# A change to a kernel

A Trainium2 kernel in raw Bass. Each change is traced through the code before it is run; then its result is given, and at the end why.

## The inputs

From the reference program:

~~~python
kernel_name = 'mk_flamingo_gated_d4_seqx_r8_32d3bf'
~~~

The reference program's inputs, by name, type and shape:

~~~text
x: float32 [8, 128, 512]
ctx_4096: float32 [8, 128, 512]
mask_BxSxS2_bk0: bool [8, 128, 128]
mask_1x1xSxS2_ff0: float32 [1, 1, 128, 128]
g_xattn: float32 [4]
g_ffn: float32 [4]
L0_xattn_Wq: float32 [512, 512]
L0_xattn_Wk: float32 [512, 128]
L0_xattn_Wv: float32 [512, 128]
L0_xattn_Wo: float32 [512, 512]
L0_ffn_A: float32 [8, 16, 512]
L0_ffn_B: float32 [8, 512, 16]
L0_ffn_Wr: float32 [8, 512]
L0_ffn_br: float32 [8]
L1_xattn_position_bias: float32 [32, 128, 128]
L1_xattn_ln_weight: float32 [512]
L1_xattn_w_q: float32 [4096, 512]
L1_xattn_w_k: float32 [4096, 512]
L1_xattn_w_v: float32 [4096, 512]
L1_xattn_w_out: float32 [512, 4096]
L1_ffn_W_base: float32 [512, 512]
L1_ffn_gate_W: float32 [8, 512]
L1_ffn_A: float32 [8, 8, 512]
L1_ffn_B: float32 [8, 512, 8]
L2_xattn_q_proj_w: float32 [4096, 512]
L2_xattn_k_proj_w: float32 [1024, 512]
L2_xattn_v_proj_w: float32 [1024, 512]
L2_xattn_o_proj_w: float32 [512, 4096]
L2_xattn_q_norm_w: float32 [128]
L2_xattn_k_norm_w: float32 [128]
L2_ffn_gate_w: float32 [1376, 512]
L2_ffn_up_w: float32 [1376, 512]
L2_ffn_down_w: float32 [512, 1376]
L2_ffn_gate_a: float32 [16, 512]
L2_ffn_gate_b: float32 [1376, 16]
L2_ffn_up_a: float32 [16, 512]
L2_ffn_up_b: float32 [1376, 16]
L2_ffn_down_a: float32 [16, 1376]
L2_ffn_down_b: float32 [512, 16]
L3_xattn_Wq: float32 [512, 4096]
L3_xattn_Wk: float32 [512, 512]
L3_xattn_Wv: float32 [512, 512]
L3_xattn_Wo: float32 [4096, 512]
L3_ffn_qweight: int32 [512, 384]
L3_ffn_weight_scale: float32 [512, 1]
L3_ffn_weight_zero_point: float32 [512, 1]
L3_ffn_bias: float32 [512]
~~~

## The kernel

This version passes the check below. Parts that the changes do not touch are left out, as marked.

~~~python
from contextlib import ExitStack
import numpy as np
import concourse.bass as bass
from concourse import mybir
F32 = mybir.dt.float32
F32R = mybir.dt.float32r
I32 = mybir.dt.int32
U8 = mybir.dt.uint8
U32 = mybir.dt.uint32
ALU = mybir.AluOpType
ACT = mybir.ActivationFunctionType
AX_X = mybir.AxisListType.X
P = 128
B = 8
D = 512
# ... lines 16 to 24 left out
EARLY = {"L0": 0, "L1": 5, "L2": 8, "L3": 8}
class Attention:
    def __init__(self, name, heads, units, period):
        self.name = name
        self.heads = heads
        self.U = units
        self.NU = heads * units
        self.period = period
        self.nb = 1 if name == "L0" else B // units
# ... lines 34 to 40 stand in the diff
        self.rstd = {}
        self.evac = {}
        self.order = []
        self.prologue()
        for i in range(self.steps):
# ... lines 46 to 48 left out
            if self.has_O(i):
                u = i - self.lag_o
                for b in self.batches(u):
                    self.tile[(u, b)] = len(self.tile) + 1
                if u % self.U == self.U - 1:
                    self.order.append(("o", u // self.U))
# ... lines 55 to 71 left out
    def prologue(self):
        both, tiles = range(2), range(B)
        norm = [("ln", 0, b) for b in tiles]
        q = [("q", 0, t) for t in both]
        if self.name == "L0":
# ... lines 77 to 82 left out
        if self.name == "L2":
            v = [("V", 1, b) for b in tiles]
            self.first = [(kind, g, b) for kind, g in (("V", 0), ("K", 0), ("K", 1)) for b in tiles]
# ... lines 86 to 132 left out
    def batches(self, i):
        if self.name == "L0":
            return [i % self.U // 2]
        t = i % self.U
        return list(range(t * self.nb, (t + 1) * self.nb))
# ... lines 138 to 140 left out
    def has_V(self, i):
        return 0 <= i - self.lag_v < self.NU
# ... lines 143 to 147 left out
def at(layer, f, k, it):
    if it is None:
        return f(k)
    grows = f(k + layer.period) - f(k)
    assert all(f(k + n * layer.period) == f(k) + n * grows for n in range(layer.lead()[1]))
    return f(k) + it * grows
# ... lines 154 to 181 left out
        L = ATT[n]
# ... lines 183 to 195 left out
def build(nc, x_in, ctx_t, mask, mask_add, gates, stream, lora_bias, position_bias, ln_weight,
          qk_norm, qweight, q_scale, q_zero, q_bias, out):
    ctx = ExitStack()
    with ctx:
        def sb(name, shape, dt=F32, stack=ctx):
            return stack.enter_context(nc.sbuf_tensor(name, shape, dt))
# ... lines 202 to 223 left out
        ident = sb("ident", [P, P])
# ... lines 225 to 231 left out
        top = sb("top", [P, 2, 4])
        sums = sb("sums", [P, 2, 4])
        inv = sb("inv", [P, 2, 4])
        def attention_buffers(stack, n):
            return {
                "qT": sb(f"qT{n}", [P, 2, TOK], F32, stack),
                "pT": sb(f"pT{n}", [P, 1 if n else 2, D], F32, stack),
                "a_hi": sb(f"a_hi{n}", [P, D], F32R, stack),
                "a_lo": sb(f"a_lo{n}", [P, D], F32R, stack),
            }
        with ExitStack() as st:
            A0 = attention_buffers(st, 0)
            A0["kT"] = sb("kT0", [P, 2, TOK], F32, st)
# ... lines 245 to 251 stand in the diff
            A1 = attention_buffers(st, 1)
            A1["ln_w"] = sb("ln_w", [P, D], F32, st)
            A1["m8"] = sb("m8", [P, B, P // 4], U32, st)
# ... lines 255 to 276 left out
        BUF = [A0, A1, A2, A3]
# ... lines 278 to 297 left out
        J = [bank("proj0"), bank("proj1")]
        S = [bank("score0"), bank("score1")]
        T = bank("turned")
        V = bank("value")
        O = [bank("outp0"), bank("outp1")]
        TV = [T, V]
        KEY_BANKS = [S[1], J[1], J[0], S[0]]
# ... lines 305 to 315 left out
        setup_done = sem("setup_done")
# ... lines 317 to 322 left out
        ln_tiny = sem("ln_tiny")
        ln_y = sem("ln_y")
        def sems(suffix, names):
# ... lines 326 to 332 stand in the diff
        ]
        FS = [
            sems("_F0", "proj low l_turned probs s_exp sx s_turned hm h_hi h_lo outp x_acc tiny"),
            sems("_F1", "proj low l_turned probs s_exp sx s_turned hm h_hi h_lo outp x_acc tiny"),
            sems("_F2", "proj low_hi low_lo silu hid h_hi h_lo dl dl_hi dl_lo outp x_acc"),
# ... lines 338 to 344 stand in the diff
        ADDS = []
        for n in range(4):
            ADDS.append((AS[n]["x_acc"], len(ATT[n].tile)))
            ADDS.append((FS[n]["x_acc"], {0: B, 1: 2 * B, 2: (HIDDEN_TILES + 1) * B, 3: B}[n]))
# ... lines 349 to 351 left out
        def f32(ap):
            return ap.bitcast(F32)
        def tokens(b):
            return slice(b * P, (b + 1) * P)
# ... lines 356 to 362 left out
        def _(sp):
# ... lines 364 to 369 left out
            for b in range(B):
                sp.wait_ge(FS[3]["x_acc"], b + 1)
                sp.dma_start(out[b], x[:, b, :]).then_inc(stored, 16)
            sp.wait_ge(stored, 16 * B)
        @block.gpsimd
# ... lines 375 to 391 stand in the diff
            def split(k, chunk_raw, chunk_hi):
                pool.wait_ge(raw_in[k % RAW], chunk_raw)
                pool.tensor_tensor(w_hi[:, k, :], raw[:, k % RAW, :], zero[:, :].to_broadcast([P, D]),
# ... lines 395 to 397 left out
                pool.tensor_tensor(w_lo[:, k, :], raw[:, k % RAW, :], f32(w_hi[:, k, :]), ALU.subtract)\
# ... lines 399 to 402 left out
            def block_keys(u):
                L, s = ATT[0], AS[0]
                r, b = u // L.U, L.batches(u)[0]
                pool.wait_ge(s["j_out"], L.evac[("k", r, b // 4)])
                if u >= 2:
                    pool.wait_ge(s["scores"], u - 1)
                pool.tensor_tensor(
                    A0["kz"][:, u % 2, :].rearrange("p (e t) -> p e t", e=4),
                    A0["kT"][:, r % 2, tokens(b)].unsqueeze(1).to_broadcast([P, 4, P]),
                    bd[:, u % 2, :].unsqueeze(2).to_broadcast([P, 4, P]), ALU.mult).then_inc(s["kz"], 1)
# ... lines 413 to 415 left out
            for i in range(ATT[0].steps):
                for c in ATT[0].order:
                    if c[0] in "kq" and c[1] and i == c[1] * 16 - (9 if c[0] == "k" else 1):
                        handed[ATT[0].chunk[c]] = i
                    if c[0] == "o" and i == c[1] * 16 + 15 + ATT[0].lag_o:
                        handed[ATT[0].chunk[c]] = i
            late = {}
            for k in range(RING):
                late.setdefault(min(handed.get(k, 0) + 3, ATT[0].NU - 1), []).append(k)
            for u in range(ATT[0].NU):
# ... lines 426 to 432 left out
        def _(pe):
            owed = [0]
            def mm(out_, l, r, start, stop):
                m = pe.matmul(out_, l, r, start=start, stop=stop, skip_group_check=True)
                return m
# ... lines 438 to 442 left out
            def mm3(out_, l, r, start, stop, last=False):
                for n, (a, b) in enumerate(((1, 0), (0, 1), (0, 0))):
                    m = mm(out_, l[a], r[b], start and n == 0, stop and n == 2)
# ... lines 446 to 451 left out
            def acts(which, kt, cols):
                hi, lo = (xt_hi, xt_lo) if which == "x" else (ct_hi, ct_lo)
# ... lines 454 to 496 left out
            def attention(n):
# ... lines 498 to 500 left out
                if n == 0:
                    pe.wait_ge(setup_done, SETUP)
# ... lines 503 to 544 left out
                def q_squares(what_f, k, it):
                    pe.wait_ge(s["sq"], at(L, lambda i: L.rstd[what_f(i)], k, it))
                    bank_ = J[(L.piece[what_f(k)] + 1) % 2][:, :]
# ... lines 548 to 559 left out
                for what in L.first[L.early:]:
                    if what[0] == "ln":
                        if n == 0 and what[2] == 0:
                            pe.wait_ge(s["v_rows"], 2)
# ... lines 564 to 567 left out
                    if what[0] == "w":
# ... lines 569 to 572 left out
                        for nt in range(KT):
                            m = pe.transpose(S[kt % 2][:, tokens(nt)], M3["wn"][:, nt, tokens(kt)], ident[:, :])
# ... lines 575 to 581 left out
                    if what == ("v0", 0, 1):
                        pe.wait_ge(s["j_out"], 2)
                        for b in range(B):
                            m = pe.transpose(TV[b // 4][:, tokens(b % 4)], buf["vT"][:, tokens(b)], ident[:, :])
                        m.then_inc(s["vt"], 1)
                def scores(k, it):
                    h, t = k // L.U, k % L.U
                    kinds = "qk" if n == 1 else "q"
                    pe.wait_ge(s["j_out"], at(L, lambda i: max(
                        L.evac[(kind, i // L.U, L.batches(i)[0] // (B // 2))] for kind in kinds), k, it))
                    if k >= 2:
                        pe.wait_ge(s["seen"] if n in (1, 2) else s["exp"], at(L, lambda i: i - 1, k, it))
                    elif n == 3:
                        pe.wait_ge(FS[3]["wT_lo"], KT)
                    bank_ = S[k % 2]
                    qT = buf["qT"][:, h % 2, :]
                    if n == 0:
                        pe.wait_ge(s["kz"], k + 1)
                        b = L.batches(k)[0]
                        mm(bank_[:, :], qT[:, tokens(b)], buf["kz"][:, k % 2, :], True, True)\
                            .then_inc(s["scores"], 1)
                        return
                    for j, b in enumerate(L.batches(k)):
                        if n == 1:
                            keys = buf["kT"][:, h % 2, tokens(b)]
                        elif n == 2:
                            kv = at(L, lambda i: i // L.U // 4, k, it)
                            keys = buf["kT"][:, kv, tokens(b)] if it is None else \
                                buf["kT"][:, bass.ds(kv, 1), tokens(b)].rearrange("p a k -> p (a k)")
                        else:
                            kv = at(L, lambda i: i // L.U // 8, k, it)
                            keys = buf["kT"][:, kv, b, :] if it is None else \
                                buf["kT"][:, bass.ds(kv, 1), b, :].rearrange("p a k -> p (a k)")
                        w = D // len(L.batches(k))
                        m = mm(bank_[:, j * w:(j + 1) * w], qT[:, tokens(b)], keys, True, True)
                        if b != L.batches(k)[-1]:
                            told(m)
                    m.then_inc(s["scores"], 1)
                def turn(k, it):
                    pe.wait_ge(s["probs"], at(L, lambda i: i + 1, k, it))
                    if k >= 1:
                        pe.wait_ge(s["pT"], at(L, lambda i: i, k, it))
                    for j in range(4):
                        m = pe.transpose(T[:, tokens(j)], probs[:, k % 2, tokens(j)], ident[:, :])
                        if j < 3:
                            told(m)
                    m.then_inc(s["turned"], 1)
                def values(k, it):
# ... lines 630 to 643 stand in the diff
                        return
                    if k >= 1:
                        pe.wait_ge(s["a_hi"], at(L, lambda i: i, k, it))
                        pe.wait_ge(s["a_lo"], at(L, lambda i: i, k, it))
                    h = k // L.U
                    if n == 1:
                        pe.wait_ge(s["j_out"], at(L, lambda i: L.evac[("v", i // L.U // 4, max(L.batches(i)))],
                                               k, it))
                    else:
                        per = 4 if n == 2 else 8
                        pe.wait_ge(s["vc"], at(L, lambda i: i // L.U // per + 1, k, it))
                    for j, b in enumerate(L.batches(k)):
                        for kt in range(L.key_tiles):
                            if n == 1:
                                v = buf["v"][:, b, tokens(h % 4)]
                            elif n == 2:
                                v = buf["vc"][:, b, :]
                            else:
                                v = buf["vc"][:, kt, b, :]
                            m = mm(V[:, tokens(j)], v, buf["pT"][:, 0, tokens(j * L.key_tiles + kt)],
                                   kt == 0, kt == L.key_tiles - 1)
# ... lines 665 to 670 stand in the diff
                    pe.wait_ge(s["a_hi"], at(L, f, k, it))
                    pe.wait_ge(s["a_lo"], at(L, f, k, it))
                    for j, b in enumerate(L.batches(k)):
                        if j not in tiles:
                            continue
                        no = L.tile[(k, b)]
                        if no > 2:
                            pe.wait_ge(s["x_acc"], at(L, lambda i: L.tile[(i, L.batches(i)[j])] - 2, k, it))
                        a = buf["a_hi"][:, tokens(j)], buf["a_lo"][:, tokens(j)]
                        mm3(O[no % 2][:, :], a, ring(c), True, True, last=True).then_inc(s["outp"], 1)
# ... lines 681 to 687 stand in the diff
                    if 1 <= k <= L.NU and n:
                        turn(k - 1, it)
                    for no, (kind, hf, kt, kts) in enumerate(L.parts(k)):
                        if n == 2 and L.has_O(k):
                            output(k - L.lag_o, it, range(2 * no, 2 * no + 2))
                        def what_f(i, kind=kind, hf=hf):
                            return (kind, i // L.U + 1, hf)
# ... lines 695 to 699 left out
                        m = by_feature(dst(what), c, "x" if kind == "q" else "c", hf,
                                       range(kt, kt + kts), last=done)
                        if done:
                            m.then_inc(s["proj"], 1)
                            if hf == 1:
                                owed[0] += 1
                    if 1 <= k <= L.NU and not n:
                        turn(k - 1, it)
                    if L.has_O(k) and not (n == 2 and L.parts(k)):
                        output(k - L.lag_o, it)
                    if L.has_V(k):
                        values(k - L.lag_v, it)
# ... lines 712 to 730 left out
            def mixture(n):
                s, buf, norm = FS[n], MIX[n], 2 * n + 1
                def piece(no, what, t):
# ... lines 734 to 737 left out
                    by_feature((S + J)[no][:, :], c, "x", t, last=True).then_inc(s["proj"], 1)
# ... lines 739 to 753 left out
                if n == 1:
                    cs = [f_chunk(1, ("W", kt)) for kt in range(KT)]
                    for b in range(B):
                        if b >= 2:
                            pe.wait_ge(s["x_acc"], b - 1)
                        by_token(O[b % 2][:, :], cs, "x", b, last=True).then_inc(s["outp"], 1)
# ... lines 760 to 769 left out
                for b in range(B):
                    pe.wait_ge(s["h_hi"], b // 4 + 1)
                    pe.wait_ge(s["h_lo"], b // 4 + 1)
                    if outs + b >= 2:
                        pe.wait_ge(s["x_acc"], outs + b - 1)
                    h = buf["h_hi"][:, tokens(b)], buf["h_lo"][:, tokens(b)]
                    mm3(O[b % 2][:, :], h, ring(c), True, True, last=True).then_inc(s["outp"], 1)
                owed[0] += 1
            def swiglu():
                s, norm = FS[2], 5
                for kind, i in NORM_ORDER[2]:
# ... lines 781 to 784 left out
                    else:
                        c = f_chunk(2, ("A",))
                        wait_norm(norm, (i + 1) * (B // 2))
                        by_feature(S[i][:, :], c, "x", i, last=True).then_inc(s["proj"], 1)
                        owed[0] += i
                pe.wait_ge(AS[3]["j_out"], ATT[3].early)
                for j in range(HIDDEN_TILES + 1):
# ... lines 792 to 823 left out
                    for b in range(B):
                        no = jj * B + b + 1
                        if no > 2:
                            pe.wait_ge(s["x_acc"], no - 2)
                        h = M2["h_hi"][:, jj % 2, tokens(b)], M2["h_lo"][:, jj % 2, tokens(b)]
                        mm3(O[b % 2][:, :], h, ring(d), True, True, last=True).then_inc(s["outp"], 1)
                    owed[0] += 1
                c = f_chunk(2, ("b",))
                for b in range(B):
                    pe.wait_ge(s["dl_hi"], b // 4 + 1)
                    pe.wait_ge(s["dl_lo"], b // 4 + 1)
                    pe.wait_ge(s["x_acc"], HIDDEN_TILES * B + b - 1)
                    dl = M2["dl_hi"][:, tokens(b)], M2["dl_lo"][:, tokens(b)]
                    mm3(O[b % 2][:, :], dl, ring(c), True, True, last=True).then_inc(s["outp"], 1)
                owed[0] += 1
            def quantised():
                s, norm = FS[3], 7
                for i in range(B + 2):
# ... lines 842 to 847 left out
                    if b >= 2:
                        pe.wait_ge(s["x_acc"], b - 1)
# ... lines 850 to 863 left out
        def _(act):
            def copy(dst, src, scale=None):
                if scale is None:
                    return act.activation(dst, src, ACT.Copy)
                return act.activation(dst, src, ACT.Copy, scale=scale)
# ... lines 869 to 872 left out
            def early_out(n, no):
# ... lines 874 to 885 left out
                copy(dst, piece_bank(L, what)).then_inc(s["j_out"], 1)
            def attention(n):
# ... lines 888 to 903 left out
                def leave_bank(what_f, k, it):
# ... lines 905 to 930 left out
                    copy(dst, src, scale).then_inc(s["j_out"], 1)
# ... lines 932 to 938 left out
                for what in L.first[L.early:]:
# ... lines 940 to 942 left out
                    if what[0] == "w":
                        kt = what[2]
                        act.wait_ge(FS[3]["w_turned"], kt + 1)
                        copy(M3["wT_hi"][:, kt, :], S[kt % 2][:, :]).then_inc(FS[3]["wT_hi"], 1)
# ... lines 947 to 957 left out
                    if what == ("v0", 0, 1):
                        act.wait_ge(s["vt"], 1)
                        for t in range(2):
                            copy(buf["v"][:, 4 * t:4 * t + 4, :], TV[t][:, :].rearrange("p (b t) -> p b t", b=4))\
                                .then_inc(s["v_rows"], 1)
                def turned_out(k, it):
                    if 1 <= k <= L.NU:
                        act.wait_ge(s["turned"], at(L, lambda i: i, k, it))
                        copy(buf["pT"][:, (k - 1) % 2 if n == 0 else 0, :], T[:, :]).then_inc(s["pT"], 1)
                def step(k, it):
                    if n:
                        turned_out(k, it)
                    if k < L.NU:
                        act.wait_ge(s["top"], at(L, lambda i: i + 1, k, it))
# ... lines 972 to 975 left out
                        src = S[k % 2] if n in (0, 3) else probs[:, k % 2, :]
                        for j in range(blocks):
                            cols = slice(j * w, (j + 1) * w)
                            e = act.activation(probs[:, k % 2, cols], src[:, cols], ACT.Exp,
                                               bias=top[:, k % 2, j:j + 1], scale=1.0,
# ... lines 981 to 984 left out
                    per = {2: 4 * L.U, 3: 8 * L.U}.get(n, 0)
                    if per and k % per == 1 and k < L.NU:
                        if k > 1:
                            act.wait_ge(s["values"], at(L, lambda i: i - 1, k, it))
                        kv = at(L, lambda i: i // per, k, it)
                        cols = bass.ds(kv * P, P)
                        if n == 2:
                            copy(buf["vc"][:, :, :], buf["v"][:, :, cols]).then_inc(s["vc"], 1)
                        else:
                            copy(buf["vc"][:, :, :, :].rearrange("p a b d -> p (a b) d"),
                                 buf["v"][:, :, :, :].rearrange("p a b d -> p (a b) d")[:, :, cols])\
                                .then_inc(s["vc"], 1)
# ... lines 997 to 1007 stand in the diff
            def mixture(n):
                s, buf, norm = FS[n], MIX[n], 2 * n + 1
                phase_start(act, norm)
                if n == 0:
                    act.dma_start(buf["ex"][:, :], lora_bias).then_inc(phase_in["F0"], 16)
                def low_out(no):
                    act.wait_ge(s["proj"], no + 1)
                    copy(buf["lgT" if no < 2 else "lowT"][:, half(no % 2)], (S + J)[no][:, :]).then_inc(s["low"], 1)
                for kind, i in NORM_ORDER[n]:
                    if kind == "early":
                        early_out(n + 1, i)
                    elif kind == "ln":
# ... lines 1020 to 1026 left out
                for t in range(2):
                    act.wait_ge(s["hm"], t + 1)
                    copy(buf["h_hi"][:, half(t)], buf["hm"][:, half(t)]).then_inc(s["h_hi"], 1)
            def swiglu():
                s, norm = FS[2], 5
                phase_start(act, norm)
                for kind, i in NORM_ORDER[2]:
                    if kind == "early":
                        early_out(3, i)
                    elif kind == "ln":
                        norm_hi(norm, i)
                    else:
                        act.wait_ge(s["proj"], i + 1)
                        copy(M2["low_hi"][:, half(i)], S[i][:, :]).then_inc(s["low_hi"], 1)
                for j in range(HIDDEN_TILES):
                    for t in range(2):
# ... lines 1043 to 1046 left out
                        act.activation(M2["sg"][:, t, :], (J if t == 0 else S)[0][:, :], ACT.Silu)\
# ... lines 1048 to 1051 left out
                        copy(M2["h_hi"][:, j % 2, half(t)], M2["hid"][:, t, :]).then_inc(s["h_hi"], 1)
                for t in range(2):
                    act.wait_ge(s["dl"], t + 1)
                    copy(M2["dl_hi"][:, half(t)], TV[t][:, :]).then_inc(s["dl_hi"], 1)
# ... lines 1056 to 1059 left out
            for kt in range(KT):
                act.dma_start(A0["ctx_raw"][:, kt, :], ctx_t[kt]).then_inc(ctx_in[kt], 16)
# ... lines 1062 to 1065 left out
            for kt in range(KT):
                act.wait_ge(ctx_in[kt], 16)
                copy(ct_hi[:, kt, :], A0["ctx_raw"][:, kt, :]).then_inc(ctx_hi_done, 1)
# ... lines 1069 to 1081 left out
        def _(dve):
# ... lines 1083 to 1102 left out
            def tile_stats(n, b):
                if n == 0:
                    dve.wait_ge(x_in_s[b // 4], 16)
                elif n % 2:
                    L = ATT[n // 2]
                    dve.wait_ge(AS[n // 2]["x_acc"], max(t for (u, tb), t in L.tile.items() if tb == b))
# ... lines 1109 to 1122 left out
            def norm_rows(n, b):
                if b >= 2:
                    dve.wait_ge(ln_turned, B * n + b - 1)
                dve.tensor_scalar(probs[:, b % 2, :], x[:, b, :], mv[:, b, 0:1], rstd[:, b:b + 1],
                                  ALU.subtract, ALU.mult).then_inc(ln_rows, 1)
            def norm_lo(n, b):
                dve.wait_ge(ln_hi, B * n + b + 1)
                dve.tensor_tensor(xt_lo[:, :, tokens(b)], TV[b % 2][:, :].rearrange("p (k t) -> p k t", k=KT),
                                  f32(xt_hi[:, :, tokens(b)]), ALU.subtract).then_inc(ln_lo, 1)
            def attention(n):
# ... lines 1133 to 1135 left out
                if n == 0:
                    for kt in range(KT):
                        dve.wait_ge(ctx_hi_done, kt + 1)
                        dve.tensor_tensor(ct_lo[:, kt, :], buf["ctx_raw"][:, kt, :], f32(ct_hi[:, kt, :]),
                                          ALU.subtract).then_inc(ctx_done, 1)
                    dve.wait_ge(setup_done, SETUP)
# ... lines 1142 to 1146 left out
                def key_rows(what):
                    m = L.rstd[what]
                    pair, second = (m - 1) // 2, (m - 1) % 2
                    dve.wait_ge(s["sq"], m)
                    dve.tensor_reduce(nt[:, 2, 4 * second:4 * second + 4],
                                      buf["sq"][:, :].rearrange("p (h d) -> p h d", h=4), AX_X, ALU.add)\
# ... lines 1153 to 1155 left out
                    base = (RSQRT + 1) * pair
# ... lines 1157 to 1159 left out
                    rk = buf["rk"][:, pair % 2, :]
# ... lines 1161 to 1168 left out
                def query_rstd(what_f, k, it, steps=(0, RSQRT + 1)):
# ... lines 1170 to 1172 left out
                    for j in range(*steps):
                        if j == 0:
                            dve.wait_ge(s["qss"], at(L, lambda i: L.rstd[what_f(i)] - 2 * B, k, it))
                            o = dve.tensor_scalar(nt[:, 0, 0:4], src, P * EPS, None, ALU.add)
                        else:
                            dve.wait_ge(s["newton"], base + j)
# ... lines 1179 to 1192 stand in the diff
                        rms_rows(s, buf, b, g)
                normed = False
                for what in L.first:
                    if what[0] == "K":
# ... lines 1197 to 1199 left out
                    elif what == ("w", 0, 0):
                        dequantise()
                    elif what[0] == "w":
                        weight_lo(what[2])
                    elif what[0] == "ln":
                        b = what[2]
                        if not normed:
# ... lines 1207 to 1211 left out
                            rows(0)
                            normed = True
                        if b + 1 < B:
                            rows(b + 1)
                        norm_lo(norm, b)
                    elif what[0] == "q" and n == 2:
                        query_rstd(lambda i: what, 0, None)
                if n == 1:
                    dve.wait_ge(phase_in["L1"], 32)
                    dve.tensor_scalar(buf["m"][:, :, :], buf["m8"][:, :, :].bitcast(U8), 1.0, MASKED,
                                      ALU.subtract, ALU.mult).then_inc(s["m_ready"], 1)
                def add_tiles(k, it, tiles=range(B), after=lambda j: None):
                    for j, b in enumerate(L.batches(k - L.lag_o)):
                        if j not in tiles:
                            continue
                        no_f = (lambda i, j=j: L.tile[(i - L.lag_o, L.batches(i - L.lag_o)[j])])
                        dve.wait_ge(s["outp"], at(L, no_f, k, it))
                        if no_f(k) > B:
                            dve.wait_ge(s["x_acc"], at(L, lambda i: no_f(i) - B, k, it))
                        dve.scalar_tensor_tensor(out=x[:, b, :], in0=O[no_f(k) % 2][:, :], scalar=g,
                                                 in1=x[:, b, :], op0=ALU.mult, op1=ALU.add)\
                            .then_inc(s["x_acc"], 1)
                        after(j)
                def tail_stats(k):
                    if L.has_O(k) and k - L.lag_o >= L.NU - L.U:
                        for b in L.batches(k - L.lag_o):
                            tile_stats(norm + 1, b)
                def step(k, it):
# ... lines 1240 to 1252 stand in the diff
                            hh = at(L, lambda i: i // L.U, k, it)
                            pb = buf["pb"][:, hh:hh + 1, :] if it is None else buf["pb"][:, bass.ds(hh, 1), :]
                            dve.tensor_tensor(pr, bank_, pb.to_broadcast([P, 4, P]), ALU.add).then_inc(s["seen"], 1)
                            dve.wait_ge(s["seen"], at(L, lambda i: i + 1, k, it))
                            b0 = L.batches(k)[0]
                            dve.tensor_tensor(pr, pr, buf["m"][:, b0:b0 + 4, :], ALU.add).then_inc(s["masked"], 1)
                            dve.wait_ge(s["masked"], at(L, lambda i: i + 1, k, it))
                            dve.tensor_reduce(top[:, k % 2, :], pr, AX_X, ALU.max, negate=True).then_inc(s["clamp"], 1)
                            dve.wait_ge(s["clamp"], at(L, lambda i: i + 1, k, it))
                            dve.tensor_scalar(top[:, k % 2, :], top[:, k % 2, :], MASKED / 10, None, ALU.min)\
                                .then_inc(s["top"], 1)
                        elif n == 2:
                            dve.wait_ge(s["rms"], at(L, lambda i: L.rstd[("q", i // L.U, i % 2)], k, it))
                            for j in range(4):
                                o = dve.scalar_tensor_tensor(
                                    out=pr[:, j, :], in0=bank_[:, j, :],
                                    scalar=buf["rq"][:, 2 * (h % 2) + k % 2, j:j + 1],
                                    in1=buf["madd"][:, :], op0=ALU.mult, op1=ALU.add)
                                if j == 3:
                                    o.then_inc(s["seen"], 1)
# ... lines 1273 to 1281 stand in the diff
                        if n == 2 and L.has_O(k):
                            add_tiles(k, it, range(2), lambda j: small(5 + j))
                        else:
# ... lines 1285 to 1290 left out
                        dve.reciprocal(inv[:, k % 2, 0:rows], sums[:, k % 2, 0:rows]).then_inc(s["inv"], 1)
                        small(7)
                        dve.wait_ge(s["inv"], at(L, lambda i: i + 1, k, it))
                        dve.tensor_tensor(pr, pr, inv[:, k % 2, 0:rows].unsqueeze(2).to_broadcast([P, rows, width]),
                                          ALU.mult).then_inc(s["probs"], 1)
                        small(8)
                    elif n == 0:
                        behind(k, it)
# ... lines 1299 to 1306 stand in the diff
                    if L.has_O(k):
                        if n == 2 and k < L.NU:
                            add_tiles(k, it, range(2, B), lambda j: small(7 + j))
                        else:
                            add_tiles(k, it)
# ... lines 1312 to 1324 stand in the diff
                    dve.wait_ge(gate_done, 1)
                if n == 1:
                    dve.wait_ge(pb_in, 16)
# ... lines 1328 to 1350 left out
            def dequantise():
# ... lines 1352 to 1359 left out
                for nt_ in range(KT):
                    dve.tensor_scalar(M3["wn"][:, nt_, :], M3["u"][:, nt_, :], M3["zp"][:, nt_:nt_ + 1],
                                      M3["sc"][:, nt_:nt_ + 1], ALU.subtract, ALU.mult).then_inc(s["wn"], 1)
                weight_lo(0)
            def weight_lo(kt):
                s = FS[3]
                dve.wait_ge(s["wT_hi"], kt + 1)
                dve.tensor_tensor(M3["wT_lo"][:, kt, :], S[kt % 2][:, :], f32(M3["wT_hi"][:, kt, :]),
                                  ALU.subtract).then_inc(s["wT_lo"], 1)
# ... lines 1369 to 1376 left out
            def mixture(n):
# ... lines 1378 to 1403 left out
                dve.tensor_tensor(pr, pr, over_experts(red), ALU.subtract).then_inc(s["probs"], 1)
                def add_out(no, b, before=None):
                    dve.wait_ge(s["outp"], no)
                    if before:
                        dve.wait_ge(s["x_acc"], before)
                    dve.scalar_tensor_tensor(out=x[:, b, :], in0=O[b % 2][:, :], scalar=g, in1=x[:, b, :],
                                             op0=ALU.mult, op1=ALU.add).then_inc(s["x_acc"], 1)
# ... lines 1411 to 1450 left out
                for t in range(2):
                    dve.wait_ge(s["h_hi"], t + 1)
                    dve.tensor_tensor(buf["h_lo"][:, half(t)], buf["hm"][:, half(t)],
                                      f32(buf["h_hi"][:, half(t)]), ALU.subtract).then_inc(s["h_lo"], 1)
                for b in range(B):
                    add_out(outs + b + 1, b, b + 1 if outs else None)
            def swiglu():
# ... lines 1458 to 1460 left out
                for t in range(2):
                    dve.wait_ge(s["low_hi"], t + 1)
                    dve.tensor_tensor(M2["low_lo"][:, half(t)], S[t][:, :], f32(M2["low_hi"][:, half(t)]),
                                      ALU.subtract).then_inc(s["low_lo"], 1)
                for j in range(HIDDEN_TILES + 1):
# ... lines 1466 to 1480 left out
                    if j == HIDDEN_TILES:
                        for t in range(2):
                            dve.wait_ge(s["dl_hi"], t + 1)
                            dve.tensor_tensor(M2["dl_lo"][:, half(t)], TV[t][:, :],
                                              f32(M2["dl_hi"][:, half(t)]), ALU.subtract).then_inc(s["dl_lo"], 1)
# ... lines 1486 to 1489 left out
            def add_tile(s, g, no, b):
                dve.wait_ge(s["outp"], no)
                if no > B:
                    dve.wait_ge(s["x_acc"], no - B)
                dve.scalar_tensor_tensor(out=x[:, b, :], in0=O[b % 2][:, :], scalar=g, in1=x[:, b, :],
                                         op0=ALU.mult, op1=ALU.add).then_inc(s["x_acc"], 1)
            def quantised():
# ... lines 1497 to 1499 left out
                def add(b):
                    dve.wait_ge(s["outp"], b + 1)
                    dve.wait_ge(s["biased"], b + 1)
                    dve.scalar_tensor_tensor(out=x[:, b, :], in0=O[b % 2][:, :], scalar=g, in1=x[:, b, :],
                                             op0=ALU.mult, op1=ALU.add).then_inc(s["x_acc"], 1)
# ... lines 1505 to 1520 left out
def by_feature_chunk(w_t, m, width=P):
# ... lines 1522 to 1594 left out
def kernel(**inputs):
# ... lines 1596 to 1598 left out
    def rows(v):
# ... lines 1600 to 1624 left out
~~~

## The check

Each version is built for the chip and then run in the instruction-level simulator with its race detector on. The run must end, and the outputs must be finite and agree with the reference within bounds. A version can fail by a data race, a semaphore race, a deadlock, NaN or inf, wrong values, a read of memory that it has not written, or a refusal by the build. The simulator fills memory that was never written with NaN and refuses most reads of bytes that still belong to an earlier tile. The race detector takes semaphore waits and drains, with what follows from them, as order. Queue order serves between TensorE's matmuls and transposes, except in the row-tile case below; on another engine it does not order a compute instruction's write after an earlier compute instruction's read, whatever the distance. It also counts as data races, when nothing orders them, two engines on one PSUM bank and 32-partition quadrant, reads included; two matmuls from different row tiles of one tiling mode into one bank and quadrant; and two Pool instructions in which different Q7 cores both read or both write the same 16 partitions, the cores being counted from each operand's start partition. A wait on an engine's compute instruction covers its earlier compute instructions. Most reads of SBUF or PSUM bytes last written under another tensor's name are refused, padding included.

## Change 1, to the kernel above

~~~diff
--- before.py
+++ after.py
@@ -34,7 +34,7 @@
         self.key_tiles = 2 if name == "L3" else 1
         self.group = 4
         self.lag_v = 2 if name == "L0" else 1
-        self.lag_o = self.lag_v + 1
+        self.lag_o = 4 if name == "L0" else 2
         self.steps = self.NU + self.lag_o
         self.piece = {}
         self.tile = {}
@@ -245,7 +245,7 @@
             A0["vT"] = sb("vT0", [P, TOK], F32, st)
             A0["v"] = sb("v0", [P, B, P], F32, st)
             A0["kz"] = sb("kz", [P, 2, D], F32, st)
-            A0["vz"] = sb("vz", [P, 2, 240], F32, st)
+            A0["ao"] = sb("ao", [P, 2, P], F32, st)
             A0["bd"] = sb("bd", [P, 2, 4], F32, st)
             A0["ctx_raw"] = sb("ctx_raw", [P, KT, TOK], F32, st)
         with ExitStack() as st:
@@ -326,7 +326,7 @@
             return {name: sem(name + suffix) for name in names.split()}
         common = "scores turned values proj outp j_out exp pT a_hi top inv probs a_lo x_acc"
         AS = [
-            sems("_L0", common + " kz vz vt v_rows"),
+            sems("_L0", common + " kz vt v_rows ao ao_turned"),
             sems("_L1", common + " seen masked clamp sum m_ready r2 added"),
             sems("_L2", common + " seen vc qss sq ksum newton rms k_turned k_out wqk"),
             sems("_L3", common + " vc"),
@@ -338,7 +338,7 @@
             sems("_F3", "codes wn w_turned wT_hi wT_lo outp biased x_acc"),
         ]
         block = ctx.enter_context(nc.Block())
-        SETUP = 8
+        SETUP = 7
         KEY_LAG = 3
         RSQRT = 11
         LN2 = 2
@@ -375,17 +375,16 @@
         def _(pool):
             bd = A0["bd"]
             pool.memset(ident[:, :], 0.0).then_inc(setup_done, 1)
-            pool.memset(A0["vz"][:, :, :], 0.0).then_inc(setup_done, 1)
             pool.memset(bd[:, :, :], 1.0).then_inc(setup_done, 1)
             pool.memset(ones[:, :], 1.0).then_inc(setup_done, 1)
             pool.memset(zero[:, :], 0.0).then_inc(setup_done, 1)
-            pool.wait_ge(setup_done, 5)
+            pool.wait_ge(setup_done, 4)
             pool.affine_select(out=ident[:, :], in_=ident[:, :], compare_op=ALU.not_equal, fill=1.0,
                                base=0, pattern=[[-1, P]], channel_multiplier=1).then_inc(setup_done, 1)
             pool.affine_select(out=bd[:, :, :], in_=bd[:, :, :], compare_op=ALU.is_ge, fill=0.0,
                                base=0, pattern=[[-64, 2], [-16, 4]], channel_multiplier=1)\
                 .then_inc(setup_done, 1)
-            pool.wait_ge(setup_done, 7)
+            pool.wait_ge(setup_done, 6)
             pool.affine_select(out=bd[:, :, :], in_=bd[:, :, :], compare_op=ALU.is_ge, fill=0.0,
                                base=15, pattern=[[64, 2], [16, 4]], channel_multiplier=-1)\
                 .then_inc(setup_done, 1)
@@ -630,14 +629,14 @@
                     pe.wait_ge(s["pT"], at(L, lambda i: i + 1, k, it))
                     if n == 0:
                         b, hf = L.batches(k)[0], k % 2
-                        pe.wait_ge(s["vz"], k + 1)
                         pair = k // 2
                         if hf == 0 and pair >= 2:
-                            pe.wait_ge(s["a_lo"], pair - 1)
+                            pe.wait_ge(s["ao"], pair - 1)
+                        kv = 2 * (k // L.U) + hf
                         for e in range(4):
-                            lo = 112 - 16 * (4 * hf + e)
-                            m = mm(V[:, tokens(pair % 2)], buf["vz"][:, k % 2, lo:lo + P],
-                                   buf["pT"][:, k % 2, tokens(e)], hf == 0 and e == 0, hf == 1 and e == 3)
+                            o = P * (pair % 2) + 16 * (4 * hf + e)
+                            m = mm(V[:, o:o + 16], buf["pT"][:, k % 2, tokens(e)],
+                                   buf["v"][:, b, 16 * kv:16 * kv + 16], True, True)
                             if e < 3:
                                 told(m)
                         m.then_inc(s["values"], 1)
@@ -665,6 +664,12 @@
                             if not (b == L.batches(k)[-1] and kt == L.key_tiles - 1):
                                 told(m)
                     m.then_inc(s["values"], 1)
+                def turn_output(pair):
+                    pe.wait_ge(s["ao"], pair + 1)
+                    if pair >= 2:
+                        pe.wait_ge(s["a_lo"], pair - 1)
+                    o = P * (2 + pair % 2)
+                    pe.transpose(V[:, o:o + P], buf["ao"][:, pair % 2, :], ident[:, :]).then_inc(s["ao_turned"], 1)
                 def output(k, it, tiles=range(B)):
                     c = chunk(lambda i: ("o", i // L.U), k, it)
                     f = (lambda i: i // 2 + 1) if n == 0 else (lambda i: i + 1)
@@ -681,7 +686,14 @@
                     if k % L.U == L.U - 1 and len(L.batches(k)) - 1 in tiles:
                         owed[0] += 1
                 def step(k, it):
-                    if k < L.NU:
+                    if n == 0:
+                        if k == 0:
+                            scores(0, it)
+                        if k + 1 < L.NU:
+                            scores(k + 1, it)
+                        if k % 2 == 0 and 0 <= k - 4 < L.NU:
+                            turn_output((k - 4) // 2)
+                    elif k < L.NU:
                         scores(k, it)
                     if n < 3 and L.NU - 1 <= k <= L.NU:
                         early(n + 1, k - (L.NU - 1))
@@ -997,11 +1009,17 @@
                     for j in range(len(L.pieces(k))):
                         leave_bank(lambda i, j=j: L.pieces(i)[j], k, it)
                     u = k - L.lag_v
-                    if L.has_V(k) and not (n == 0 and u % 2 == 0):
+                    if n == 0 and L.has_V(k) and u % 2 == 1:
+                        act.wait_ge(s["values"], u + 1)
+                        copy(buf["ao"][:, u // 2 % 2, :], V[:, tokens(u // 2 % 2)]).then_inc(s["ao"], 1)
+                    if n == 0 and k % 2 == 0 and 0 <= k - 4 < L.NU:
+                        pair = (k - 4) // 2
+                        act.wait_ge(s["ao_turned"], pair + 1)
+                        copy(buf["a_hi"][:, 0:P], V[:, tokens(2 + pair % 2)]).then_inc(s["a_hi"], 1)
+                    if n and L.has_V(k):
                         act.wait_ge(s["values"], at(L, lambda i: i - L.lag_v + 1, k, it))
                         w = L.nb * P
-                        o = u // 2 % 2 * P if n == 0 else 0
-                        copy(buf["a_hi"][:, 0:w], V[:, o:o + w]).then_inc(s["a_hi"], 1)
+                        copy(buf["a_hi"][:, 0:w], V[:, 0:w]).then_inc(s["a_hi"], 1)
                     for j in range(len(L.value_pieces(k))):
                         leave_bank(lambda i, j=j: L.value_pieces(i)[j], k, it)
                 run_steps(act, L, step)
@@ -1179,14 +1197,6 @@
                             o = rsqrt_step(j - 1, nt[:, 0, 0:4], buf["rq"][:, 2 * (h % 2) + part, :],
                                            nt[:, 1, 0:4])
                         o.then_inc(s["rms"] if j == RSQRT else s["newton"], 1)
-                def padded_values(k):
-                    r, b, hf = k // L.U, L.batches(k)[0], k % 2
-                    if k >= 2:
-                        dve.wait_ge(s["values"], k - 1)
-                    kv = 2 * r + hf
-                    dve.wait_ge(s["v_rows"], b // 4 + 1)
-                    dve.tensor_copy(buf["vz"][:, k % 2, 112:128], buf["v"][:, b, 16 * kv:16 * kv + 16])\
-                        .then_inc(s["vz"], 1)
                 def rows(b):
                     norm_rows(norm, b)
                     if n == 1:
@@ -1240,13 +1250,18 @@
                     def small(a, b=None):
                         if n == 2 and 1 <= k <= L.NU and L.pieces(k - 1):
                             query_rstd(lambda i: L.pieces(i - 1)[0], k, it, (a, b or a + 1))
+                    def row_maxima(k):
+                        dve.wait_ge(s["scores"], at(L, lambda i: i + 1, k, it))
+                        dve.tensor_reduce(top[:, k % 2, 0:rows], S[k % 2][:, :].rearrange("p (j t) -> p j t", j=rows),
+                                          AX_X, ALU.max, negate=True).then_inc(s["top"], 1)
+                    width = L.key_tiles * P
+                    rows = D // width
                     if k < L.NU:
                         h = k // L.U
-                        width = L.key_tiles * P
-                        rows = D // width
                         bank_ = S[k % 2][:, :].rearrange("p (j t) -> p j t", j=rows)
                         pr = probs[:, k % 2, :].rearrange("p (j t) -> p j t", j=rows)
-                        dve.wait_ge(s["scores"], at(L, lambda i: i + 1, k, it))
+                        if n in (1, 2):
+                            dve.wait_ge(s["scores"], at(L, lambda i: i + 1, k, it))
                         if n in (1, 2) and k >= 2:
                             dve.wait_ge(s["turned"], at(L, lambda i: i - 1, k, it))
                         if n == 1:
@@ -1273,9 +1288,13 @@
                                 small(j)
                             dve.wait_ge(s["seen"], at(L, lambda i: i + 1, k, it))
                             dve.tensor_reduce(top[:, k % 2, :], pr, AX_X, ALU.max, negate=True).then_inc(s["top"], 1)
+                        elif n == 3:
+                            row_maxima(k)
                         else:
-                            dve.tensor_reduce(top[:, k % 2, 0:rows], bank_, AX_X, ALU.max, negate=True)\
-                                .then_inc(s["top"], 1)
+                            if k == 0:
+                                row_maxima(0)
+                            if k + 1 < L.NU:
+                                row_maxima(k + 1)
                         small(4)
                         if n == 0:
                             behind(k, it)
@@ -1299,8 +1318,6 @@
                     if n:
                         through(k, it, small)
                 def behind(k, it):
-                    if 1 <= k <= L.NU:
-                        padded_values(k - 1)
                     if k:
                         through(k - 1, it)
                 def through(k, it, small=lambda a, b=None: None):
@@ -1312,13 +1329,15 @@
                     elif n == 2 and k < L.NU:
                         small(9, 11)
                     small(11)
-                    u = k - L.lag_v
-                    if L.has_V(k) and not (n == 0 and u % 2 == 0):
-                        f = (lambda i: (i - L.lag_v) // 2 + 1) if n == 0 else (lambda i: i - L.lag_v + 1)
-                        dve.wait_ge(s["a_hi"], at(L, f, k, it))
+                    if n == 0 and k % 2 == 0 and 0 <= k - 4 < L.NU:
+                        pair = (k - 4) // 2
+                        dve.wait_ge(s["a_hi"], pair + 1)
+                        dve.tensor_tensor(buf["a_lo"][:, 0:P], V[:, tokens(2 + pair % 2)],
+                                          f32(buf["a_hi"][:, 0:P]), ALU.subtract).then_inc(s["a_lo"], 1)
+                    if n and L.has_V(k):
+                        dve.wait_ge(s["a_hi"], at(L, lambda i: i - L.lag_v + 1, k, it))
                         w = L.nb * P
-                        o = u // 2 % 2 * P if n == 0 else 0
-                        dve.tensor_tensor(buf["a_lo"][:, 0:w], V[:, o:o + w], f32(buf["a_hi"][:, 0:w]),
+                        dve.tensor_tensor(buf["a_lo"][:, 0:w], V[:, 0:w], f32(buf["a_hi"][:, 0:w]),
                                           ALU.subtract).then_inc(s["a_lo"], 1)
                     tail_stats(k)
                 if n == 0:
~~~

### Trace

**Step 1. The hunks.**
- `lag_o` for L0 goes from 3 to 4; other layers stay at 2.
- Buffer `vz` is replaced by `ao` [P, 2, P].
- Semaphore `vz` is removed; `ao` and `ao_turned` are added.
- `SETUP` goes from 8 to 7.
- Pool: the `vz` memset is removed; the waits go 5→4 and 7→6.
- PE `values` (n = 0): operands are swapped, the output is 16 columns of `V` at `o`, and the wait on `a_lo` becomes a wait on `ao`.
- PE `turn_output`: transposes `ao` into `V` columns 256–511.
- PE `step`: L0 scores run one step ahead; `turn_output` runs at even k ≥ 4.
- ACT: copies `V`→`ao` and `V`→`a_hi` at new points.
- DVE: `padded_values` is removed, with its waits on `values` and `v_rows`.
- DVE: `row_maxima` is added, one step ahead for L0.
- DVE: the `scores` wait is kept for n in (1, 2); n = 3 calls `row_maxima(k)`.
- DVE `behind`: drops the `padded_values` call.
- DVE `through`: L0's `a_lo` now reads `V[:, tokens(2 + pair % 2)]`.

**Step 2. Setup counts.** Four memsets give 4, matching `wait_ge(setup_done, 4)`. Two selects give 6, and the third gives 7 = `SETUP`. The counts agree.

**Step 3. Shapes.** From `c[1] * 16`, U = 16, so b = (k % 16) // 2 and pair = k // 2. The stationary operand is `pT[:, k % 2, tokens(e)]`, 128×128; the moving operand is 16 columns of `v`. For pair 0, hf = 0 gives o = 0, 16, 32, 48 and hf = 1 gives 64 to 112. Pair 1 covers 128–255. `turn_output` uses o = 256 or 384. All of these lie in the single 512-column fp32 bank `V`, on all 128 partitions. Every matmul has start and stop set and nothing accumulates, so clearing written-bits does no harm. All 128 columns of a slot are written before the `ao` copy.

**Step 4. Who now guards `buf["v"]`?** ACT writes it in the prologue, each copy with `.then_inc(s["v_rows"], 1)`. The removed DVE wait covered the old reader; PE is now the reader. PE holds `pe.wait_ge(s["v_rows"], 2)` at `("ln", ·, 0)`. Besides that, `values(0)` waits `pT >= 1`, a later ACT instruction, and the check lets that wait cover ACT's earlier ones. The read is ordered.

**Step 5. Step order on bank `V`.** PE step k: `scores(k+1)`, `turn_output((k-4)//2)` for even k ≥ 4, `turn(k-1)`, `output(k-4)`, `values(k-2)`. ACT step k, printed part: exp(k), then the `ao` copy when u = k−2 is odd, then the `a_hi` copy when k is even and ≥ 4. `turned_out` runs at the top only `if n`; its L0 call lies in lines left out, and is not visible in the hunk from `leave_bank` to `run_steps`.

**Step 6. The first `ao` copy, ACT step 3.** It waits `values >= 2`, so `values(1)` of PE step 3 is complete, and it reads columns 0–127. The next PE access to `V` is `turn_output(0)` in step 4, which has `pe.wait_ge(s["ao"], pair + 1)` = 1. `values(2)` follows in the PE queue. Both writes come after the copy, so this one is closed.

**Step 7. The `a_hi` copy, ACT step 4, against `values(2)`.** ACT waits `ao_turned >= 1` and reads columns 256–383. PE step 4 continues with `output(0)`. With f(0) = 0 // 2 + 1 it would wait `a_hi >= 1` and `a_lo >= 1`, and that would place `values(2)` after both readers. Whether `output` runs at an even index depends on `has_O`, which is left out. The printed lines bear on it. In the passing version `a_hi` count 1 came at ACT step 3 (u = 1), after `values(1)` of PE step 3. `output` precedes `values` within a PE step. With `lag_o = 3`, `output(0)` at PE step 3 would have waited for `a_hi >= 1` before issuing `values(1)`, which is a deadlock. So in the passing code `output` runs only at odd u, first `output(1)` at step 4. This also fits `handed` at `c[1] * 16 + 15 + lag_o` and one tile per pair. With `lag_o = 4`, `output(1)` moves to step 5, and step 4 has no `output`.

**Step 8. What else holds `values(2)` in PE step 4?** Its waits are `pT >= 3`, and `ao >= pair - 1` only for pair ≥ 2; here pair = 1. `turn(3)` before it waits `probs >= 4` and `pT >= 3`.
- `pT` = 3 is the copy of turn(2), issued by PE in step 3. `turned_out(k)` waits `turned >= k` and yields count k, so count 3 belongs to ACT step 3, or at the latest to the unseen lines 997 onward ahead of the printed `V` copies. It precedes the `a_hi` copy of step 4.
- `probs` = 4 comes from DVE step 3, after exp(3); it depends on nothing ACT does late in step 4.

No wait places `values(2)`, which writes columns 128–191, after or before ACT's read of columns 256–383. Both follow the transpose and nothing more. The Trainium skill, "PSUM — Partial Sum Buffer", states that different addresses in one bank and quadrant still collide, and the check counts two engines on one bank and quadrant as a race. This pair is unordered on every schedule.

**Step 9. DVE's `a_lo` read.** `through(4)` runs in `behind(5)`, waits `a_hi >= 1` and reads `V` columns 256–383. `values(2)` has no wait on `a_lo`, and DVE's only link to PE step 4 is `scores >= 6`, issued before `values(2)`. This is a second unordered pair on `V`. `values(3)` is covered, since `output(1)` precedes it in step 5 and waits `a_lo >= 1`.

**Step 10. Middle and last trips.** Step 10: `turn_output(3)` waits `ao >= 4` and `a_lo >= 2`; `values(8)` waits `ao >= 3`, already met. ACT's `a_hi` copy of pair 3 again overlaps `values(8)`. The last pair, at k = NU+2, has no `values` after it; steps = NU+4 includes it and `output(NU-1)` at NU+3.

**Step 11. Scores one step ahead.** `scores(k+1)` waits `exp >= k`, covering exp(k−1), the last ACT reader of that bank. `row_maxima(k+1)` writes `top[:, (k+1) % 2]`, last read by exp(k−1); its wait on `scores >= k+2` follows that `exp` wait, so the overwrite is ordered. Pool's `block_keys(u)` waits `scores >= u-1` and keeps pace. For n = 3, `row_maxima(k)` carries the same wait as before.

**Step 12. Deadlock before the race?** PE step 4: `scores(5)` needs exp(3), `turn_output(0)` needs ACT step 3, and `turn(3)` needs DVE step 3, whose `through(2)` needs no `a_hi`. `output(1)` in step 5 needs DVE step 5's `behind`, which follows `row_maxima(6)`; `scores(6)` is issued earlier in PE step 5. No cycle shows in the printed lines. Where `scores(15)`'s successor at k = 15 needs the next head's `j_out` one step sooner depends on `parts`, left out, and comes much later.

**Step 13. Weighing.** Setup, shapes, operands and the `v` read close. The first fault is at step 4 of L0: PE's `values(2)` writes bank `V` while ACT's `a_hi` copy, and then DVE's `a_lo` read, use the same bank and quadrants with no wait between them. It rests on the inference in step 7 that `output` skips even indices. A possible deadlock at the head boundary ranks behind it. The forecast is a data race as a PSUM bank conflict.

Verdict before the run: it fails with a data race (chance of passing: 7 in 100).

### Result

The version failed with a data race.

~~~text
PsumBankConflict: PSUM bank conflict (core 0): Activation READ(value) and the earlier PE WRITE(value) both use PSUM bank 5, partitions 0-31, and nothing orders them: the earlier instruction is PE instruction #162 and engine Activation is only synchronized with PE instructions through #158.
Prior Instruction I-706 :  PE Matmult out=[dt.float32@value_set+176:[[512, 128], [1, 16]]] in=[dt.float32@v0_set+128:[[1024, 128], [1, 16]], dt.float32@pT0_set+384:[[1024, 128], [1, 128]]] start_tensor_calc=True stop_tensor_calc=True tile_size=(128, 128) tile_position=(0, 0)  update:S[values_L0]++1
Current Instruction I-11419 : ACT Activation wait:S[ao_turned_L0]>=1 out=[dt.float32r@a_hi0_set:[[512, 128], [1, 128]]] in=[dt.float32@value_set+256:[[512, 128], [1, 128]], 0, 1, 0] func=ActivationFunctionType.Copy  update:S[a_hi_L0]++1
~~~

## Trying a fix

Steps 7 to 9 found this fault. Matmult #162 writes `value_set+176`: `values(2)`, e = 3. The `a_hi0_set` Activation reads `value_set+256`, synchronized through #158 only. Running the even-step transpose after `values` removes both overlaps; `values` must then wait for the preceding `ao` copy.

~~~diff
--- before.py
+++ after.py
@@ -631,6 +631,6 @@
                         b, hf = L.batches(k)[0], k % 2
                         pair = k // 2
-                        if hf == 0 and pair >= 2:
-                            pe.wait_ge(s["ao"], pair - 1)
+                        if hf == 0 and pair >= 1:
+                            pe.wait_ge(s["ao"], pair)
                         kv = 2 * (k // L.U) + hf
                         for e in range(4):
@@ -692,6 +692,4 @@
                         if k + 1 < L.NU:
                             scores(k + 1, it)
-                        if k % 2 == 0 and 0 <= k - 4 < L.NU:
-                            turn_output((k - 4) // 2)
                     elif k < L.NU:
                         scores(k, it)
@@ -722,4 +720,6 @@
                     if L.has_V(k):
                         values(k - L.lag_v, it)
+                    if n == 0 and k % 2 == 0 and 0 <= k - 4 < L.NU:
+                        turn_output((k - 4) // 2)
                     if n == 2:
                         for what in L.pieces(k):
~~~

The `ao_turned` increment now follows `values(2)`, and `output(1)` waits for `a_hi` and `a_lo` before `values(3)`. The new wait `ao >= 1` is met by ACT step 3, which needs only `values(1)`, so no cycle appears. Waiting for `a_lo` inside `values(2)` would instead deadlock through `row_maxima(6)`. The remaining risk is the left-out head boundary, where `scores(16)` now comes one step sooner; a pass is likely. Chance of passing: 76 in 100.

The patched version passed the check.

The run confirms the reordered program under the check; it was not run on a chip. It cures the fault: the transpose and its readers stay in `V`, now between `values` calls. Given up is the readers' overlap with `values(k - 2)`. The raised `ao` wait was not tested alone. ACT step 3 needs more than `values(1)`: its exp also waits `top >= 4`, which rests on `scores(3)` of PE step 2, so there is still no cycle there. That `output(1)` stands ahead of `values(3)` rests on `has_O`, which is left out. "removes both overlaps" is too wide: for `values(2)`, `row_maxima(6)` already ordered the `a_lo` read. The forecast's head boundary rested on left-out lines; the run ended.

## Why change 1 failed

The rule comes from the Trainium skill, "PSUM — Partial Sum Buffer": two engines may not use one bank and quadrant unordered, even at different columns.

Before the change, `output(1)` likely stood ahead of `values(2)`, and its `a_hi` and `a_lo` waits held the write back; `lag_o = 4` moves it a step later. The change also puts `turn_output(0)` ahead of `values(2)` in PE step 4, and ScalarE's `a_hi` copy waits for that transpose, so the copy can run while `values(2)` writes the bank.

A chip would be harmed when the two overlap (not run): the skill page reports `PSUM_COLLISION` and wrong read data.

The trace in hindsight. Step 8 decided it and named the reported pair.

Step 9 is false: "DVE's only link to PE step 4 is `scores >= 6`". `behind(5)` follows `row_maxima(6)`, which waits `scores >= 7`. That count comes from `scores(6)` in PE step 5, after `values(2)`, so the `a_lo` read is ordered. The second fault as steps 9 and 13 place it, against `values(2)`, does not exist. In the failing version the printed lines leave such a pair open only at the end of L0: from k = NU−1 no `row_maxima(k + 1)` precedes `behind(k)`, so no printed wait orders the `a_lo` reads of DVE steps NU−1 and NU+1 against `values(NU-4)` and `values(NU-2)`. The patched version orders these too, since each such read follows a transpose issued after that `values` call.

Step 7 inferred the left-out `has_O`; the message agrees, since no `a_hi` wait holds `values(2)`. Step 8 guessed where L0's `turned_out` call stands, and its "unseen lines 997 onward" is false: those lines stand in the diff and hold no such call, so the call lies in left-out lines before them. Step 8's "Both follow the transpose and nothing more" likely understates the order: the message has ScalarE synchronized four PE instructions before the reported matmul, which still leaves all of `values(2)` uncovered.

The patched version keeps scores one step ahead and ends, so step 12's deadlock doubt did not materialize there.

To carry over. When a change packs a second producer's output into spare columns of a PSUM bank, or shifts a pipeline lag, list each engine's access to that bank step by step and find a wait, or a chain of waits, that orders every cross-engine pair sharing a quadrant. Disjoint columns in one bank and quadrant give no protection.
